# Drain-phase reordering of the pipelined post-LN kernel: steps around and after the last tile on GpSimd, ScalarE, VectorE and TensorE

A Trainium2 kernel in raw Bass, reviewed for correctness before it was run.

## The reference

~~~python
import numpy as np
import jax
import jax.numpy as jnp
def _softmax(x, axis=-1):
    return jax.nn.softmax(x, axis=axis)
def _gelu(x):
    return jax.nn.gelu(x, approximate=True)
def _silu(x):
    return jax.nn.silu(x)
def _sigmoid(x):
    return jax.nn.sigmoid(x)
def _layernorm(x, axis=-1, eps=1e-05):
    m = jnp.mean(x, axis=axis, keepdims=True)
    v = jnp.var(x, axis=axis, keepdims=True)
    return (x - m) / jnp.sqrt(v + eps)
def _scatter_add(tgt, idx, src, axis=0):
    return tgt.at[idx].add(src)
def _segment_sum(src, seg, n):
    return jax.ops.segment_sum(src, seg, n)
kernel_name = 'mk_seq_postln_d1_jaxref_r4_28171b'
def setup_inputs(seed: int=0):
    np.random.seed(seed)
    _w = jnp.asarray
    def _L0_attn_setup():
        import jax, jax.numpy as jnp
        import numpy as np
        ETA = 0.01
        ALPHA = 0.95
        THRESHOLD = 1.0
        B, S, IN, OUT = (4, 512, 512, 512)
        def _reference_tuple_inner(x, W, target_W, delta_W):
            y = jnp.einsum('bsi,oi->bso', x, W + delta_W)
            predicted = jnp.einsum('bsi,oi->bso', x, target_W)
            teach = y - predicted
            surprise = jnp.mean(jnp.linalg.norm(teach, axis=-1))
            denom = jnp.float32(B * S)
            delta = jnp.einsum('bso,bsi->oi', teach, x) / denom
            new_delta_W = jnp.where(surprise > THRESHOLD, ALPHA * delta_W + ETA * delta, delta_W)
            return (y, new_delta_W)
        key = jax.random.key(seed)
        k1, k2, k3, k4 = jax.random.split(key, 4)
        bound = 1.0 / np.sqrt(IN)
        x = jax.random.normal(k1, (B, S, IN), dtype=jnp.float32)
        W = jax.random.uniform(k2, (OUT, IN), jnp.float32, -bound, bound)
        target_W = jax.random.uniform(k3, (OUT, IN), jnp.float32, -bound, bound)
        delta_W = 0.01 * jax.random.normal(k4, (OUT, IN), dtype=jnp.float32)
        return {'x': x, 'W': W, 'target_W': target_W, 'delta_W': delta_W}
    _L0_attn_in = _L0_attn_setup()
    def _L0_ffn_setup():
        import jax, jax.numpy as jnp
        import numpy as np
        TARGET_SPARSITY = 0.9
        LN_EPS = 1e-05
        def ternary_quant(W):
            scale = jnp.mean(jnp.abs(W))
            q = jnp.clip(jnp.round(W / (scale + 1e-08)), -1.0, 1.0) * scale
            return W + jax.lax.stop_gradient(q - W)
        def layernorm(x, gamma, beta):
            mu = jnp.mean(x, axis=-1, keepdims=True)
            var = jnp.var(x, axis=-1, keepdims=True)
            return (x - mu) * jax.lax.rsqrt(var + LN_EPS) * gamma + beta
        key = jax.random.key(seed)
        ks = jax.random.split(key, 3)
        B, S, D, N = (4, 512, 512, 2048)
        x = jax.random.normal(ks[0], (B, S, D), dtype=jnp.float32)
        W_syn = jax.random.normal(ks[1], (N, D), dtype=jnp.float32) * (1.0 / np.sqrt(D))
        b_syn = jnp.zeros((N,), dtype=jnp.float32)
        W_out = jax.random.normal(ks[2], (D, N), dtype=jnp.float32) * (1.0 / np.sqrt(N))
        b_out = jnp.zeros((D,), dtype=jnp.float32)
        gamma = jnp.ones((D,), dtype=jnp.float32)
        beta = jnp.zeros((D,), dtype=jnp.float32)
        return {'x': x, 'W_syn': W_syn, 'b_syn': b_syn, 'W_out': W_out, 'b_out': b_out, 'gamma': gamma, 'beta': beta}
    _L0_ffn_in = _L0_ffn_setup()
    _d = {'L0_attn_x': _L0_attn_in['x'], 'L0_attn_W': _L0_attn_in['W'], 'L0_attn_target_W': _L0_attn_in['target_W'], 'L0_attn_delta_W': _L0_attn_in['delta_W'], 'L0_ffn_W_syn': _L0_ffn_in['W_syn'], 'L0_ffn_b_syn': _L0_ffn_in['b_syn'], 'L0_ffn_W_out': _L0_ffn_in['W_out'], 'L0_ffn_b_out': _L0_ffn_in['b_out'], 'L0_ffn_gamma': _L0_ffn_in['gamma'], 'L0_ffn_beta': _L0_ffn_in['beta']}
    _x0 = _d['L0_attn_x']
    _d['L0_attn_x'] = jax.random.normal(jax.random.fold_in(jax.random.key(seed), 1), (8, 512, 512), dtype=_x0.dtype)
    del _x0
    return _d
def reference(L0_attn_x, L0_attn_W, L0_attn_target_W, L0_attn_delta_W, L0_ffn_W_syn, L0_ffn_b_syn, L0_ffn_W_out, L0_ffn_b_out, L0_ffn_gamma, L0_ffn_beta):
    def _L0_attn_ref(x, W, target_W, delta_W):
        import jax, jax.numpy as jnp
        import numpy as np
        ETA = 0.01
        ALPHA = 0.95
        THRESHOLD = 1.0
        B, S, IN, OUT = (4, 512, 512, 512)
        def _reference_tuple_inner(x, W, target_W, delta_W):
            y = jnp.einsum('bsi,oi->bso', x, W + delta_W)
            predicted = jnp.einsum('bsi,oi->bso', x, target_W)
            teach = y - predicted
            surprise = jnp.mean(jnp.linalg.norm(teach, axis=-1))
            denom = jnp.float32(B * S)
            delta = jnp.einsum('bso,bsi->oi', teach, x) / denom
            new_delta_W = jnp.where(surprise > THRESHOLD, ALPHA * delta_W + ETA * delta, delta_W)
            return (y, new_delta_W)
        return _reference_tuple_inner(x, W, target_W, delta_W)[0]
    def _L0_ffn_ref(x, W_syn, b_syn, W_out, b_out, gamma, beta):
        import jax, jax.numpy as jnp
        import numpy as np
        TARGET_SPARSITY = 0.9
        LN_EPS = 1e-05
        def ternary_quant(W):
            scale = jnp.mean(jnp.abs(W))
            q = jnp.clip(jnp.round(W / (scale + 1e-08)), -1.0, 1.0) * scale
            return W + jax.lax.stop_gradient(q - W)
        def layernorm(x, gamma, beta):
            mu = jnp.mean(x, axis=-1, keepdims=True)
            var = jnp.var(x, axis=-1, keepdims=True)
            return (x - mu) * jax.lax.rsqrt(var + LN_EPS) * gamma + beta
        B, S, D = x.shape
        N = W_syn.shape[0]
        x_flat = x.reshape(-1, D)
        z = x_flat @ ternary_quant(W_syn).T + b_syn
        k = max(1, int(N * (1.0 - TARGET_SPARSITY)))
        topv, _ = jax.lax.top_k(z, k)
        thresh = topv[:, -1:]
        hidden = jnp.where(z >= thresh, jax.nn.relu(z), 0.0)
        out = hidden @ ternary_quant(W_out).T + b_out
        out = out.reshape(B, S, D)
        return layernorm(x + out, gamma, beta)
    x = L0_attn_x
    x = _layernorm(x + _L0_attn_ref(x, L0_attn_W, L0_attn_target_W, L0_attn_delta_W), axis=-1)
    x = _layernorm(x + _L0_ffn_ref(x, L0_ffn_W_syn, L0_ffn_b_syn, L0_ffn_W_out, L0_ffn_b_out, L0_ffn_gamma, L0_ffn_beta), axis=-1)
    return x
_drawn_inputs = setup_inputs
def setup_inputs(seed=0):
    import zlib
    import numpy as np
    out = dict(_drawn_inputs(seed))
    spreads = {'L0_ffn_b_syn': (0.0, 0.1),
     'L0_ffn_b_out': (0.0, 0.1),
     'L0_ffn_gamma': (1.0, 0.2),
     'L0_ffn_beta': (0.0, 0.1)}
    factors = {}
    for name, (base, spread) in spreads.items():
        noise = np.random.default_rng([zlib.crc32(name.encode()), seed]).standard_normal(out[name].shape)
        drawn = base * np.exp(spread * noise) if base else spread * noise
        out[name] = jnp.asarray(drawn.astype(out[name].dtype))
    for name, factor in factors.items():
        out[name] = (out[name] * factor).astype(out[name].dtype)
    return out
~~~

## The kernel before

This version passed the check below.

~~~python
import concourse.bass as bass
from concourse import mybir
from contextlib import ExitStack
FP32 = mybir.dt.float32
FP16 = mybir.dt.float16
I32 = mybir.dt.int32
ALU = mybir.AluOpType
ACT = mybir.ActivationFunctionType
AX = mybir.AxisListType.X
P = 128
TOK, D, N = 4096, 512, 2048
TILES = TOK // P
PAIRS = TILES // 2
KD = D // P
KN = N // P
QB = 4
HALF = N // 2
BANK = 512
TOPK = max(1, int(N * (1.0 - 0.9)))
LN_EPS = 1e-5
H_LIMIT = 16384.0
X_SCALE = 512.0
U_SCALE = X_SCALE * X_SCALE
VAR_EPS = LN_EPS * X_SCALE * X_SCALE
ROUNDS = 5
SPREAD = 1.2965
MIDDLE = TOPK - 4.5
SIGN_MID = 2 * MIDDLE - N
SLOPE = 0.9 / (2 * N * 0.1755)
DAMP = 0.4
GATE = 8.5
T_MIN = 1e-18
LOWEST = -3.0e38
L_SEL, L_MM3, L_LN2, L_OUT = 4, 5, 6, 7
A_LN1, A_MM1 = 2, 3
FIRST, LAST = -A_MM1, TILES - 1 + L_OUT
ZS, XS, OS, CS = 6, 9, 3, ROUNDS
def live(t):
    return 0 <= t < TILES
def upto(t):
    return min(max(t + 1, 0), TILES)
def postln_kernel(nc, x, xT, wT, dwT, w_synT, b_syn, w_outT, b_out, gamma, beta, out):
    ctx = ExitStack()
    with ctx:
        def sb(name, shape, dt=FP32):
            return ctx.enter_context(nc.sbuf_tensor(name, shape, dt))
        def pb(name, shape, dt=FP32):
            return ctx.enter_context(nc.psum_tensor(name, shape, dt))
        def sem(name):
            return ctx.enter_context(nc.semaphore(name))
        def wait(eng, s, value):
            if value > 0:
                eng.wait_ge(s, value)
        t_syn = sb("t_syn", [P, KD, N], FP16)
        t_out = sb("t_out", [P, KN, D], FP16)
        weff = sb("weff", [P, KD, D])
        bias_z = sb("bias_z", [P, N])
        vecs = sb("vecs", [P, 3, D])
        bout_s, gamma_s, beta_s = vecs[:, 0, :], vecs[:, 1, :], vecs[:, 2, :]
        ones = sb("ones", [P, P])
        place = sb("place", [P, 8])
        cst = sb("cst", [P, 4])
        xT_sb = sb("xT_sb", [P, 2, KD, 2 * P])
        x1s = sb("x1s", [P, XS, D])
        x1b = sb("x1b", [P, 2, D])
        x1g = sb("x1g", [P, 2, D])
        xh = sb("xh", [P, 2, 2, D], FP16)
        xhT = sb("xhT", [P, 2, 2 * KD, P], FP16)
        z_sb = sb("z_sb", [P, ZS, N])
        w_sb = sb("w_sb", [P, N])
        hh = sb("hh", [P, 2, 2, N], FP16)
        hT = sb("hT", [P, 2, 2, KN, P], FP16)
        junk = sb("junk", [P, 2, N], FP16)
        junk_ln = sb("junk_ln", [P, 3, D], FP16)
        y_sb = sb("y_sb", [P, 2, D])
        sums = sb("sums", [P, 2, 2])
        nmean = sb("nmean", [P, 2, 2])
        ss = sb("ss", [P, 2, 3])
        var = sb("var", [P, 2, 3])
        rs = sb("rs", [P, 2, 3])
        b3 = sb("b3", [P, 2])
        t_col = sb("t_col", [P, CS])
        ng = sb("ng", [P, CS])
        dev = sb("dev", [P, 2, CS])
        signs = sb("signs", [P, CS])
        tmp = sb("tmp", [P, 8, CS])
        start = sb("start", [P, 4])
        m8 = sb("m8", [P, 2, 8])
        pick = sb("pick", [P, 2, 8])
        thr = sb("thr", [P, 2])
        hit = sb("hit", [P, 2])
        ok = sb("ok", [P, 2])
        flag = sb("flag", [1, 1], I32)
        psyn = sb("psyn", [P, KD])
        nsyn = sb("nsyn", [P, KD])
        pout = sb("pout", [P, KD])
        wsum = sb("wsum", [P, KD])
        wmean = sb("wmean", [P, KD])
        part = sb("part", [P, 3])
        sc = sb("sc", [P, 16])
        bst = sb("bst", [P, KD, 6])
        bmv = sb("bmv", [P, 2])
        z_ps = pb("z_ps", [P, 2, HALF])
        u_ps = pb("u_ps", [P, BANK])
        o_ps = [pb(f"o_ps{k}", [P, BANK]) for k in range(OS)]
        neg = hT[:, 0, 0, :, :].rearrange("p k t -> p (k t)")
        syn_in = [z_sb[:, k, :] for k in range(KD)]
        out_in = [z_sb[:, KD + k, :] for k in range(2)] + \
                 [hh[:, k, :, :].rearrange("p h n -> p (h n)").bitcast(FP32) for k in range(2)]
        dw_in = w_sb[:, :].rearrange("p (k n) -> p k n", k=KD)
        ident = y_sb[:, 0, 0:P]
        x_loaded = [sem(f"x_loaded{j}") for j in range(2)]
        weff_loaded = sem("weff_loaded")
        syn_loaded = [sem(f"syn_loaded{k}") for k in range(KD)]
        out_loaded = [sem(f"out_loaded{k}") for k in range(KD)]
        vec_loaded = sem("vec_loaded")
        bsyn_loaded = sem("bsyn_loaded")
        stored = [sem(f"stored{j}") for j in range(2)]
        pool_setup = sem("pool_setup")
        consts_made = sem("consts_made")
        weff_added = sem("weff_added")
        weff_summed = sem("weff_summed")
        wmean_made = sem("wmean_made")
        weff_made = sem("weff_made")
        vecs_made = sem("vecs_made")
        abs_summed = sem("abs_summed")
        nnz_summed = sem("nnz_summed")
        part_summed = sem("part_summed")
        sums_ready = sem("sums_ready")
        scaled = sem("scaled")
        t_syn_made = sem("t_syn_made")
        t_out_made = sem("t_out_made")
        setup_step = sem("setup_step")
        sigma_var = sem("sigma_var")
        sigma_step = sem("sigma_step")
        u_ready = sem("u_ready")
        sq_done = [sem(f"sq_done{k}") for k in range(3)]
        neg_means = sem("neg_means")
        ln_var = sem("ln_var")
        rs_ready = sem("rs_ready")
        b3_ready = sem("b3_ready")
        x1_ready = sem("x1_ready")
        x_hi = sem("x_hi")
        x_lo = sem("x_lo")
        xT_done = [sem(f"xT_done{j}") for j in range(2)]
        z_ready = sem("z_ready")
        z_evac = sem("z_evac")
        t_reset = sem("t_reset")
        counted = sem("counted")
        update_step = sem("update_step")
        updated = sem("updated")
        masked = sem("masked")
        max8_done = sem("max8_done")
        thr_made = sem("thr_made")
        selected = sem("selected")
        flag_ready = sem("flag_ready")
        flag_read = sem("flag_read")
        h_made = sem("h_made")
        h_hi = sem("h_hi")
        h_lo = sem("h_lo")
        hiT = [sem(f"hiT{j}") for j in range(2)]
        loT = [sem(f"loT{j}") for j in range(2)]
        x1b_made = sem("x1b_made")
        x1g_made = sem("x1g_made")
        m3_done = sem("m3_done")
        r_made = sem("r_made")
        centred = sem("centred")
        v_made = sem("v_made")
        y_ready = sem("y_ready")
        def ln_no(s):
            return s + A_LN1 + 1
        def mean_no(s):
            return s - L_LN2 + 1
        def counts_to(s):
            return sum(upto(s - r) for r in range(ROUNDS))
        block = ctx.enter_context(nc.Block())
        @block.sync
        def _(sp):
            xT_v = xT.rearrange("(k p) t -> p k t", p=P)
            out_v = out.rearrange("(t p) d -> p t d", p=P)
            syn_v = w_synT.rearrange("(k p) n -> p k n", p=P)
            outw_v = w_outT.rearrange("(k p) d -> p k d", p=P)
            def load(pair):
                j = pair % 2
                wait(sp, u_ready, 2 * pair - 2)
                sp.dma_start(xT_sb[:, j, :, :], xT_v[:, :, pair * 2 * P:(pair + 1) * 2 * P]).then_inc(x_loaded[j], 16)
            for k in range(KD):
                sp.dma_start(syn_in[k], syn_v[:, k, :]).then_inc(syn_loaded[k], 16)
            sp.dma_start(weff[:, :, :], wT.rearrange("(k p) n -> p k n", p=P)).then_inc(weff_loaded, 16)
            sp.dma_start(dw_in, dwT.rearrange("(k p) n -> p k n", p=P)).then_inc(weff_loaded, 16)
            load(0)
            sp.dma_start(bias_z[:, :], b_syn.rearrange("(a n) -> a n", a=1).broadcast_to([P, N]))\
                .then_inc(bsyn_loaded, 16)
            for k, src in enumerate((b_out, gamma, beta)):
                sp.dma_start(vecs[:, k, :], src.rearrange("(a n) -> a n", a=1).broadcast_to([P, D])).then_inc(vec_loaded, 16)
            load(1)
            for k in range(KD):
                dst = out_in[k].rearrange("p (c d) -> p c d", d=D)
                sp.dma_start(dst, outw_v[:, QB * k:QB * (k + 1), :]).then_inc(out_loaded[k], 16)
            def transpose_x(t):
                j = t % 2
                sp.wait_ge(x_hi, t + 1)
                sp.wait_ge(x_lo, t + 1)
                wait(sp, z_ready, 2 * t - 2)
                sp.dma_start_transpose(out=xhT[:, j, :, :], in_=xh[:, j, :, :].rearrange("p h d -> p (h d)"))\
                    .then_inc(xT_done[j], 16)
            def transpose_hi(t):
                j = t % 2
                sp.wait_ge(h_hi, t + 1)
                wait(sp, m3_done, t - 1)
                sp.dma_start_transpose(out=hT[:, j, 0, :, :], in_=hh[:, j, 0, :]).then_inc(hiT[j], 16)
            def transpose_lo(t):
                j = t % 2
                sp.wait_ge(h_lo, t + 1)
                wait(sp, m3_done, t - 1)
                sp.dma_start_transpose(out=hT[:, j, 1, :, :], in_=hh[:, j, 1, :]).then_inc(loT[j], 16)
            def store(t):
                j = t % 2
                sp.wait_ge(y_ready, t + 1)
                sp.dma_start(out_v[:, t:t + 1, :], y_sb[:, j:j + 1, :]).then_inc(stored[j], 16)
            for s in range(FIRST, LAST + 1):
                if live(s - L_MM3):
                    transpose_lo(s - L_MM3)
                if s % 2 and 2 <= (s + 5) // 2 < PAIRS:
                    load((s + 5) // 2)
                if live(s + A_LN1):
                    transpose_x(s + A_LN1)
                if live(s - L_OUT):
                    store(s - L_OUT)
                if live(s - L_SEL):
                    transpose_hi(s - L_SEL)
            for j in range(2):
                sp.wait_ge(stored[j], 16 * (TILES // 2))
        @block.gpsimd
        def _(pool):
            g = nc.gpsimd
            made = 0
            for ap, value in ((ident, 0.0), (ones[:, :], 1.0), (cst[:, 0:3], -0.5), (cst[:, 3:4], 0.5),
                              (sums[:, :, :], 0.0), (ss[:, :, :], 0.0), (nmean[:, :, :], 0.0), (t_col[:, :], 0.0),
                              (ng[:, :], 0.0), (dev[:, :, :], 0.0), (signs[:, :], 0.0)):
                g.memset(ap, value).then_inc(pool_setup, 1)
                made += 1
            for k in range(8):
                g.memset(place[:, k:k + 1], float(N - 2 * (TOPK - 1 - k))).then_inc(pool_setup, 1)
                made += 1
            pool.wait_ge(pool_setup, made)
            g.affine_select(out=ident, in_=ident, compare_op=ALU.not_equal, fill=1.0, base=0,
                            pattern=[[-1, P]], channel_multiplier=1).then_inc(consts_made, 1)
            pool.wait_ge(consts_made, 1)
            pool.wait_ge(weff_loaded, 32)
            for k in range(KD):
                g.tensor_tensor(weff[:, k, :], weff[:, k, :], dw_in[:, k, :], ALU.add).then_inc(pool_setup, 1)
            for k in range(KD):
                pool.wait_ge(pool_setup, made + k + 1)
                g.tensor_tensor(weff[:, k, k * P:(k + 1) * P], weff[:, k, k * P:(k + 1) * P], ident, ALU.add)\
                    .then_inc(weff_added, 1)
            pool.wait_ge(weff_summed, KD)
            g.tensor_scalar(wmean[:, :], wsum[:, :], -1.0 / D, None, ALU.mult).then_inc(wmean_made, 1)
            pool.wait_ge(vec_loaded, 48)
            g.tensor_scalar(vecs[:, :, :], vecs[:, :, :], X_SCALE, None, ALU.mult).then_inc(vecs_made, 1)
            def sigma():
                pool.wait_ge(sigma_var, 1)
                g.tensor_tensor(start[:, 0:1], sc[:, 14:15], cst[:, 3:4], ALU.pow).then_inc(sigma_step, 1)
                pool.wait_ge(sigma_step, 1)
                g.tensor_scalar(start[:, 1:2], start[:, 0:1], SPREAD, bmv[:, 0:1], ALU.mult, ALU.add).then_inc(sigma_step, 1)
                g.tensor_scalar(start[:, 2:3], start[:, 0:1], -SLOPE, None, ALU.mult).then_inc(sigma_step, 1)
                pool.wait_ge(sigma_step, 3)
            def means(s):
                j, d, e = s % 2, s - L_LN2, s - L_OUT
                wait(pool, r_made, upto(d))
                wait(pool, v_made, upto(e))
                wait(pool, sq_done[1], upto(d - 2))
                wait(pool, sq_done[2], upto(e - 2))
                g.tensor_scalar(nmean[:, j, :], sums[:, j, :], -1.0 / D, None, ALU.mult).then_inc(neg_means, 1)
            def scales(s):
                j, a, d, e = s % 2, s + A_LN1, s - L_LN2, s - L_OUT
                wait(pool, sq_done[0], upto(a))
                wait(pool, sq_done[1], upto(d))
                wait(pool, sq_done[2], upto(e))
                g.tensor_scalar(var[:, j, :], ss[:, j, :], 1.0 / D, VAR_EPS, ALU.mult, ALU.add).then_inc(ln_var, 1)
                pool.wait_ge(ln_var, ln_no(s))
                g.tensor_tensor(rs[:, j, :], var[:, j, :], cst[:, 0:3], ALU.pow).then_inc(rs_ready, 1)
                if live(e):
                    pool.wait_ge(rs_ready, ln_no(s))
                    g.tensor_tensor(b3[:, j:j + 1], nmean[:, j, 1:2], rs[:, j, 2:3], ALU.mult).then_inc(b3_ready, 1)
            def add_bout(t):
                pool.wait_ge(x1_ready, t + 1)
                wait(pool, r_made, t - 1)
                g.tensor_tensor(x1b[:, t % 2, :], x1s[:, t % XS, :], bout_s, ALU.add).then_inc(x1b_made, 1)
            def add_beta(t):
                wait(pool, v_made, t - 1)
                g.tensor_tensor(x1g[:, t % 2, :], x1s[:, t % XS, :], beta_s, ALU.add).then_inc(x1g_made, 1)
            steps_made = [0]
            def step(ins):
                steps_made[0] += 1
                ins.then_inc(update_step, 1)
                return steps_made[0]
            def update(s):
                new, old = dev[:, s % 2, :], dev[:, (s + 1) % 2, :]
                q = [tmp[:, k, :] for k in range(8)]
                pool.wait_ge(counted, counts_to(s - 1))
                wait(pool, selected, upto(s - L_SEL - 1))
                made_dev = step(g.tensor_scalar(new, signs[:, :], SIGN_MID, None, ALU.add))
                pool.wait_ge(update_step, made_dev)
                crossed = step(g.tensor_tensor(q[0], new, old, ALU.mult))
                squared = step(g.tensor_tensor(q[1], new, new, ALU.mult))
                pool.wait_ge(update_step, crossed)
                damp = step(g.tensor_scalar(q[2], q[0], 0.0, -DAMP, ALU.is_lt, ALU.mult))
                pool.wait_ge(update_step, squared)
                far = step(g.tensor_scalar(q[3], q[1], GATE ** 2, None, ALU.is_gt))
                pool.wait_ge(update_step, damp)
                less = step(g.tensor_tensor(q[4], q[2], ng[:, :], ALU.mult))
                pool.wait_ge(update_step, far)
                moved = step(g.tensor_tensor(q[5], q[3], new, ALU.mult))
                pool.wait_ge(update_step, less)
                slope = step(g.tensor_tensor(ng[:, :], ng[:, :], q[4], ALU.add))
                pool.wait_ge(update_step, max(slope, moved))
                by = step(g.tensor_tensor(q[6], q[5], ng[:, :], ALU.mult))
                pool.wait_ge(update_step, by)
                at = step(g.tensor_tensor(q[7], t_col[:, :], q[6], ALU.add))
                pool.wait_ge(update_step, at)
                g.tensor_scalar(t_col[:, :], q[7], T_MIN, None, ALU.max).then_inc(updated, 1)
                pool.wait_ge(updated, s)
            def reset(t):
                c = t % CS
                step(g.tensor_copy(t_col[:, c:c + 1], start[:, 1:2]))
                step(g.tensor_copy(ng[:, c:c + 1], start[:, 2:3]))
                last = step(g.memset(dev[:, t % 2, c:c + 1], 0.0))
                pool.wait_ge(update_step, last)
            for s in range(FIRST, LAST + 1):
                if s == 0:
                    sigma()
                if 1 <= s <= TILES + ROUNDS - 2:
                    update(s)
                if live(s):
                    reset(s)
                if live(s + A_LN1) or live(s - L_LN2) or live(s - L_OUT):
                    scales(s)
                l, d = s + 1 - L_MM3, s + 1 - L_LN2
                if live(s - L_SEL):
                    pool.wait_ge(h_made, s - L_SEL + 1)
                if live(l):
                    if l == 0:
                        pool.wait_ge(vecs_made, 1)
                    add_bout(l)
                if live(d):
                    add_beta(d)
                if live(d) or live(d - 1):
                    means(s + 1)
        @block.scalar
        def _(act):
            a_ = nc.scalar
            for k in range(KD):
                act.wait_ge(syn_loaded[k], 16)
                wait(act, abs_summed, k - 1)
                a_.activation(junk[:, k % 2, :], syn_in[k], ACT.Abs, accum_out=psyn[:, k:k + 1]).then_inc(abs_summed, 1)
            for k in range(KD):
                act.wait_ge(weff_added, k + 1)
                a_.activation(weff[:, k, :], weff[:, k, :], ACT.Identity, scale=U_SCALE, accum_out=wsum[:, k:k + 1])\
                    .then_inc(weff_summed, 1)
            act.wait_ge(wmean_made, 1)
            for k in range(KD):
                a_.activation(weff[:, k, :], weff[:, k, :], ACT.Identity, bias=wmean[:, k:k + 1]).then_inc(weff_made, 1)
            def sum_out(k):
                act.wait_ge(out_loaded[k], 16)
                act.wait_ge(nnz_summed, KD)
                act.wait_ge(abs_summed, KD + k - 1)
                a_.activation(junk[:, k % 2, :], out_in[k], ACT.Abs, accum_out=pout[:, k:k + 1]).then_inc(abs_summed, 1)
            def sum_nnz(k):
                act.wait_ge(t_syn_made, k + 1)
                act.wait_ge(abs_summed, KD)
                wait(act, nnz_summed, k - 1)
                a_.activation(junk[:, k % 2, :], t_syn[:, k, :], ACT.Square, accum_out=nsyn[:, k:k + 1])\
                    .then_inc(nnz_summed, 1)
            def square1(s, t):
                act.wait_ge(u_ready, t + 1)
                wait(act, ln_var, ln_no(s - 2))
                wait(act, sq_done[0], t)
                a_.activation(junk_ln[:, 0, :], u_ps[:, :], ACT.Square, scale=1.0 / X_SCALE,
                              accum_out=ss[:, s % 2, 0:1]).then_inc(sq_done[0], 1)
            def square2(s, t):
                act.wait_ge(neg_means, mean_no(s))
                act.wait_ge(r_made, t + 1)
                wait(act, ln_var, ln_no(s - 2))
                wait(act, sq_done[1], t)
                a_.activation(junk_ln[:, 1, :], o_ps[t % OS][:, :], ACT.Square, bias=nmean[:, s % 2, 0:1],
                              accum_out=ss[:, s % 2, 1:2]).then_inc(sq_done[1], 1)
            def square3(s, t):
                act.wait_ge(neg_means, mean_no(s))
                act.wait_ge(v_made, t + 1)
                wait(act, ln_var, ln_no(s - 2))
                wait(act, sq_done[2], t)
                a_.activation(junk_ln[:, 2, :], o_ps[t % OS][:, :], ACT.Square, bias=nmean[:, s % 2, 1:2],
                              accum_out=ss[:, s % 2, 2:3]).then_inc(sq_done[2], 1)
            done = [0]
            def count(t, r):
                if r == 0:
                    act.wait_ge(z_evac, 2 * t + 2)
                    wait(act, updated, t)
                    bias = start[:, 1:2]
                else:
                    act.wait_ge(updated, t + r)
                    bias = t_col[:, t % CS:t % CS + 1]
                if t == 0 and r == 0:
                    act.wait_ge(sigma_step, 3)
                    act.wait_ge(abs_summed, 2 * KD)
                wait(act, counted, done[0] - 1)
                a_.activation(junk[:, done[0] % 2, :], z_sb[:, t % ZS, :], ACT.Sign, bias=bias,
                              scale=-1.0, accum_out=signs[:, t % CS:t % CS + 1]).then_inc(counted, 1)
                done[0] += 1
            def ln1_out(s, t):
                act.wait_ge(rs_ready, ln_no(s))
                wait(act, x1g_made, t - XS + 1)
                a_.activation(x1s[:, t % XS, :], u_ps[:, :], ACT.Copy, scale=rs[:, s % 2, 0:1]).then_inc(x1_ready, 1)
            def hi_x(t):
                act.wait_ge(x1_ready, t + 1)
                wait(act, xT_done[t % 2], 16 * (t // 2))
                a_.activation(xh[:, t % 2, 0, :], x1s[:, t % XS, :], ACT.Copy).then_inc(x_hi, 1)
            def ln3_out(s, t):
                act.wait_ge(b3_ready, t + 1)
                wait(act, stored[t % 2], 16 * (t // 2))
                a_.activation(y_sb[:, t % 2, :], o_ps[t % OS][:, :], ACT.Identity, bias=b3[:, s % 2:s % 2 + 1],
                              scale=rs[:, s % 2, 2:3]).then_inc(y_ready, 1)
            def hi_h(t):
                act.wait_ge(h_made, t + 1)
                wait(act, h_lo, t - 1)
                wait(act, hiT[t % 2], 16 * (t // 2))
                a_.activation(hh[:, t % 2, 0, :], z_sb[:, t % ZS, :], ACT.Copy).then_inc(h_hi, 1)
            for s in range(FIRST, LAST + 1):
                m, f, n = s, s - L_SEL, s + 1
                if live(f):
                    count(f, 4)
                if live(s - 3):
                    count(s - 3, 3)
                if live(s + A_LN1):
                    ln1_out(s, s + A_LN1)
                    hi_x(s + A_LN1)
                if live(s - L_OUT):
                    ln3_out(s, s - L_OUT)
                if live(s - 2):
                    count(s - 2, 2)
                if live(s - 1):
                    count(s - 1, 1)
                if live(f):
                    hi_h(f)
                if s == -1:
                    for k in range(KD):
                        sum_nnz(k)
                    for k in range(KD):
                        sum_out(k)
                if live(m):
                    count(m, 0)
                if live(n + A_LN1):
                    square1(n, n + A_LN1)
                if live(n - L_LN2):
                    square2(n, n - L_LN2)
                if live(n - L_OUT):
                    square3(n, n - L_OUT)
        @block.vector
        def _(dve):
            v = nc.vector
            nstep = [0]
            def link(ins):
                nstep[0] += 1
                ins.then_inc(setup_step, 1)
                dve.wait_ge(setup_step, nstep[0])
            def ternary(dst, src, hi, lo, done, k):
                wait(dve, done, k)
                link(v.tensor_scalar(neg, src, lo, None, ALU.is_lt))
                v.scalar_tensor_tensor(dst, src, hi, neg, ALU.is_gt, ALU.subtract).then_inc(done, 1)
            def scaling():
                dve.wait_ge(bsyn_loaded, 16)
                link(v.tensor_reduce(sc[:, 3:4], bias_z[:, :], AX, ALU.max))
                link(v.tensor_scalar(sc[:, 3:4], sc[:, 3:4], 0.0, None, ALU.max))
                link(v.scalar_tensor_tensor(sc[:, 4:5], sc[:, 0:1], float(D), sc[:, 3:4], ALU.mult, ALU.add))
                link(v.tensor_scalar(sc[:, 4:5], sc[:, 4:5], 1e-20, None, ALU.max))
                link(v.tensor_scalar(sc[:, 5:6].bitcast(I32), sc[:, 4:5].bitcast(I32), 0x7F800000, None,
                                     ALU.bitwise_and))
                link(v.reciprocal(sc[:, 6:7], sc[:, 5:6]))
                link(v.tensor_scalar(sc[:, 6:7], sc[:, 6:7], H_LIMIT, None, ALU.mult))
                link(v.tensor_scalar(bias_z[:, :], bias_z[:, :], sc[:, 6:7], None, ALU.mult))
                link(v.tensor_scalar(sc[:, 7:8], sc[:, 0:1], sc[:, 6:7], 1.0 / X_SCALE, ALU.mult, ALU.mult))
            def spread():
                for k in range(KD):
                    v.bn_stats(bst[:, k, :], bias_z[:, k * BANK:(k + 1) * BANK]).then_inc(setup_step, 1)
                    nstep[0] += 1
                dve.wait_ge(setup_step, nstep[0])
                link(v.bn_aggr(bmv[:, :], bst[:, :, :]))
                dve.wait_ge(sums_ready, 2)
                link(v.tensor_reduce(sc[:, 12:13], o_ps[1][:, 0:KD], AX, ALU.add))
                link(v.tensor_scalar(sc[:, 13:14], sc[:, 7:8], sc[:, 7:8], X_SCALE * X_SCALE / N, ALU.mult, ALU.mult))
                v.scalar_tensor_tensor(sc[:, 14:15], sc[:, 12:13], sc[:, 13:14], bmv[:, 1:2], ALU.mult, ALU.add)\
                    .then_inc(sigma_var, 1)
            def out_part():
                dve.wait_ge(abs_summed, 2 * KD)
                v.tensor_reduce(part[:, 1:2], pout[:, :], AX, ALU.add).then_inc(part_summed, 1)
            def out_scale():
                dve.wait_ge(sums_ready, 3)
                link(v.tensor_scalar(sc[:, 8:9], o_ps[2][:, 0:1], 1.0 / (N * D), None, ALU.mult))
                link(v.tensor_scalar(sc[:, 9:10], sc[:, 8:9], 1e-8, 0.5, ALU.add, ALU.mult))
                link(v.tensor_scalar(sc[:, 10:11], sc[:, 9:10], -1.0, None, ALU.mult))
                link(v.tensor_scalar(sc[:, 11:12], sc[:, 5:6], sc[:, 8:9], X_SCALE / H_LIMIT, ALU.mult, ALU.mult))
            def out_weights(k):
                ternary(t_out[:, QB * k:QB * (k + 1), :].rearrange("p c d -> p (c d)"), out_in[k],
                        sc[:, 9:10], sc[:, 10:11], t_out_made, k)
            def lo_h(t):
                j = t % 2
                dve.wait_ge(h_hi, t + 1)
                wait(dve, loT[j], 16 * (t // 2))
                v.tensor_tensor(hh[:, j, 1, :], z_sb[:, t % ZS, :], hh[:, j, 0, :], ALU.subtract).then_inc(h_lo, 1)
            def below(t):
                dve.wait_ge(updated, t + ROUNDS - 1)
                wait(dve, max8_done, t)
                z = z_sb[:, t % ZS, :]
                v.scalar_tensor_tensor(w_sb[:, :], z, t_col[:, t % CS:t % CS + 1], z, ALU.is_le, ALU.mult)\
                    .then_inc(masked, 1)
            def top8(t):
                dve.wait_ge(masked, t + 1)
                v.max(out=m8[:, t % 2, :], in_=w_sb[:, :]).then_inc(max8_done, 1)
            def select(t):
                j, c = t % 2, t % CS
                dve.wait_ge(max8_done, t + 1)
                dve.wait_ge(counted, counts_to(t + L_SEL - 1) + 1)
                v.tensor_scalar(pick[:, j, :], place[:, :], signs[:, c:c + 1], None, ALU.is_equal, ALU.add,
                                accum_out=hit[:, j:j + 1]).then_inc(thr_made, 1)
                dve.wait_ge(thr_made, 2 * t + 1)
                v.scalar_tensor_tensor(ok[:, j:j + 1], m8[:, j, 0:1], t_col[:, c:c + 1], hit[:, j:j + 1],
                                       ALU.is_lt, ALU.mult).then_inc(selected, 1)
                v.scalar_tensor_tensor(pick[:, j, :], place[:, :], signs[:, c:c + 1], m8[:, j, :],
                                       ALU.is_equal, ALU.mult, accum_out=thr[:, j:j + 1]).then_inc(thr_made, 1)
            def evac(t, c):
                dve.wait_ge(z_ready, 2 * t + c + 1)
                if c == 0:
                    wait(dve, h_lo, t - ZS + 1)
                v.scalar_tensor_tensor(z_sb[:, t % ZS, c * HALF:(c + 1) * HALF], z_ps[:, c, :], sc[:, 7:8],
                                       bias_z[:, c * HALF:(c + 1) * HALF], ALU.mult, ALU.add).then_inc(z_evac, 1)
            def lo_x(t):
                j = t % 2
                dve.wait_ge(x_hi, t + 1)
                wait(dve, xT_done[j], 16 * (t // 2))
                v.tensor_tensor(xh[:, j, 1, :], x1s[:, t % XS, :], xh[:, j, 0, :], ALU.subtract).then_inc(x_lo, 1)
            def general(t):
                j = t % 2
                dve.wait_ge(flag_ready, t + 1)
                v.tensor_copy(flag[:, :], z_ps[0:1, 0, 0:1]).then_inc(flag_read, 1)
                dve.wait_ge(flag_read, t + 1)
                good = dve.value_load(flag[0:1, 0:1], min_val=0, max_val=P)
                with dve.If(good != P):
                    v.tensor_copy(w_sb[:, :], z_sb[:, t % ZS, :])
                    dve.drain()
                    full, last = divmod(TOPK - 1, 8)
                    with dve.Fori(0, full):
                        v.max(out=m8[:, j, :], in_=w_sb[:, :])
                        dve.drain()
                        v.match_replace(out=w_sb[:, :], in_to_replace=m8[:, j, :], in_values=w_sb[:, :],
                                        imm_value=LOWEST)
                        dve.drain()
                    v.max(out=m8[:, j, :], in_=w_sb[:, :])
                    dve.drain()
                    v.tensor_scalar(thr[:, j:j + 1], m8[:, j, last:last + 1], 0.0, None, ALU.max)
                    dve.drain()
            def hidden(t):
                dve.wait_ge(thr_made, 2 * t + 2)
                z = z_sb[:, t % ZS, :]
                v.scalar_tensor_tensor(z, z, thr[:, t % 2:t % 2 + 1], z, ALU.is_ge, ALU.mult).then_inc(h_made, 1)
            def centre(s, t):
                dve.wait_ge(rs_ready, ln_no(s))
                v.scalar_tensor_tensor(o_ps[t % OS][:, :], o_ps[t % OS][:, :], nmean[:, s % 2, 0:1], gamma_s,
                                       ALU.add, ALU.mult).then_inc(centred, 1)
            def add_v(s, t):
                dve.wait_ge(centred, t + 1)
                dve.wait_ge(x1g_made, t + 1)
                wait(dve, neg_means, mean_no(s - 1))
                v.scalar_tensor_tensor(o_ps[t % OS][:, :], o_ps[t % OS][:, :], rs[:, s % 2, 1:2], x1g[:, t % 2, :],
                                       ALU.mult, ALU.add, accum_out=sums[:, (s + 1) % 2, 1:2]).then_inc(v_made, 1)
            def add_r(s, t):
                dve.wait_ge(m3_done, t + 1)
                dve.wait_ge(x1b_made, t + 1)
                wait(dve, neg_means, mean_no(s - 1))
                v.scalar_tensor_tensor(o_ps[t % OS][:, :], o_ps[t % OS][:, :], sc[:, 11:12], x1b[:, t % 2, :],
                                       ALU.mult, ALU.add, accum_out=sums[:, (s + 1) % 2, 0:1]).then_inc(r_made, 1)
            dve.wait_ge(abs_summed, KD)
            v.tensor_reduce(part[:, 0:1], psyn[:, :], AX, ALU.add).then_inc(part_summed, 1)
            dve.wait_ge(sums_ready, 1)
            link(v.tensor_scalar(sc[:, 0:1], o_ps[0][:, 0:1], 1.0 / (N * D), None, ALU.mult))
            link(v.tensor_scalar(sc[:, 1:2], sc[:, 0:1], 1e-8, 0.5, ALU.add, ALU.mult))
            link(v.tensor_scalar(sc[:, 2:3], sc[:, 1:2], -1.0, None, ALU.mult))
            for k in range(KD):
                ternary(t_syn[:, k, :], syn_in[k], sc[:, 1:2], sc[:, 2:3], t_syn_made, k)
                if k == KD - 2:
                    lo_x(0)
            for s in range(FIRST, LAST + 1):
                m, f, l, d = s, s - L_SEL, s - L_MM3, s - L_LN2
                if live(l):
                    lo_h(l)
                if s == 0:
                    scaling()
                if live(m):
                    evac(m, 0)
                    evac(m, 1)
                if s == 0:
                    spread()
                    out_part()
                if live(f):
                    below(f)
                    top8(f)
                    select(f)
                if live(s + A_LN1) and s + A_LN1 > 0:
                    lo_x(s + A_LN1)
                if s == 1:
                    out_scale()
                    out_weights(0)
                    out_weights(1)
                if s in (2, 3):
                    out_weights(s)
                if live(f):
                    general(f)
                    hidden(f)
                if live(d):
                    centre(s, d)
                    add_v(s, d)
                if live(l):
                    add_r(s, l)
        @block.tensor
        def _(pe):
            mm = nc.tensor.matmul
            def mm1(t):
                j = (t // 2) % 2
                pe.wait_ge(x_loaded[j], 16 * (t // 4 + 1))
                wait(pe, x1_ready, t)
                for k in range(KD):
                    last = mm(u_ps[:, :], xT_sb[:, j, k, (t % 2) * P:(t % 2 + 1) * P], weff[:, k, :],
                              start=k == 0, stop=k == KD - 1)
                last.then_inc(u_ready, 1)
            def mm2(t, c):
                j = t % 2
                if c == 0:
                    pe.wait_ge(xT_done[j], 16 * (t // 2 + 1))
                    wait(pe, flag_read, t - L_SEL)
                wait(pe, z_evac, 2 * t + c - 1)
                for k in range(KD):
                    for h in range(2):
                        for b in range(HALF // BANK):
                            n0 = c * HALF + b * BANK
                            last = mm(z_ps[:, c, b * BANK:(b + 1) * BANK], xhT[:, j, h * KD + k, :],
                                      t_syn[:, k, n0:n0 + BANK], start=k == 0 and h == 0,
                                      stop=k == KD - 1 and h == 1)
                last.then_inc(z_ready, 1)
            def mm3_hi(t):
                j = t % 2
                pe.wait_ge(hiT[j], 16 * (t // 2 + 1))
                wait(pe, y_ready, t - OS + 1)
                for c in range(KN):
                    mm(o_ps[t % OS][:, :], hT[:, j, 0, c, :], t_out[:, c, :], start=c == 0, stop=False)
            def mm3_lo(t):
                j = t % 2
                pe.wait_ge(loT[j], 16 * (t // 2 + 1))
                for c in range(KN):
                    last = mm(o_ps[t % OS][:, :], hT[:, j, 1, c, :], t_out[:, c, :], start=False, stop=c == KN - 1)
                last.then_inc(m3_done, 1)
            def flags(s, t):
                pe.wait_ge(selected, t + 1)
                pe.wait_ge(z_evac, 2 * upto(s))
                wait(pe, flag_read, t)
                mm(z_ps[0:1, 0, 0:1], ones[:, 0:1], ok[:, t % 2:t % 2 + 1], start=True, stop=True).then_inc(flag_ready, 1)
            def total(dst, src, n):
                pe.wait_ge(part_summed if n != 2 else nnz_summed, (1, KD, 2)[n - 1])
                mm(dst, ones[:, :], src, start=True, stop=True).then_inc(sums_ready, 1)
            pe.wait_ge(consts_made, 1)
            total(o_ps[0][:, 0:1], part[:, 0:1], 1)
            pe.wait_ge(weff_made, KD)
            for s in range(FIRST, LAST + 1):
                f, l, n = s - L_SEL, s - L_MM3, s + 1
                if live(l):
                    if l == 0:
                        pe.wait_ge(t_out_made, KD)
                    mm3_hi(l)
                    mm3_lo(l)
                if live(f):
                    flags(s, f)
                if live(s + A_MM1):
                    mm1(s + A_MM1)
                if live(n):
                    if n == 0:
                        pe.wait_ge(t_syn_made, KD)
                    mm2(n, 0)
                    mm2(n, 1)
                if n == 0:
                    total(o_ps[1][:, 0:KD], nsyn[:, :], 2)
                if n == 1:
                    total(o_ps[2][:, 0:1], part[:, 1:2], 3)
_INS = ["x", "xT", "wT", "dwT", "w_synT", "b_syn", "w_outT", "b_out", "gamma", "beta"]
def kernel(L0_attn_x, L0_attn_W, L0_attn_target_W, L0_attn_delta_W, L0_ffn_W_syn, L0_ffn_b_syn, L0_ffn_W_out,
           L0_ffn_b_out, L0_ffn_gamma, L0_ffn_beta):
    import numpy as np
    import concourse.bacc as bacc
    from concourse.bass_utils import run_bass_kernel_spmd
    x = np.asarray(L0_attn_x)
    shape = x.shape
    x = x.reshape(TOK, D)
    host = {"x": x, "xT": x.T, "wT": np.asarray(L0_attn_W).T, "dwT": np.asarray(L0_attn_delta_W).T,
            "w_synT": np.asarray(L0_ffn_W_syn).T, "b_syn": np.asarray(L0_ffn_b_syn),
            "w_outT": np.asarray(L0_ffn_W_out).T, "b_out": np.asarray(L0_ffn_b_out),
            "gamma": np.asarray(L0_ffn_gamma), "beta": np.asarray(L0_ffn_beta)}
    nc = bacc.Bacc("TRN2", target_bir_lowering=False, num_devices=1)
    arrays, args = {}, []
    for name in _INS:
        a = np.ascontiguousarray(host[name])
        arrays[f"in_{name}"] = a
        args.append(nc.dram_tensor(f"in_{name}", a.shape, mybir.dt.from_np(a.dtype), kind="ExternalInput").ap())
    args.append(nc.dram_tensor("out_y", (TOK, D), FP32, kind="ExternalOutput").ap())
    postln_kernel(nc, *args)
    r = run_bass_kernel_spmd(nc, [arrays], core_ids=[0])
    return r.results[0]["out_y"].reshape(shape)
~~~

## The change

Once no new tiles enter the pipeline, the steady-state instruction order leaves engines waiting on each other. The change gives the drain steps their own order. GpSimd runs the threshold update for the next step early, ScalarE runs its counts before the layer-norm squares and outputs, VectorE starts the mask before the low-half split, and TensorE issues the flag matmul ahead of the third matmul. The arithmetic and the steady-state steps are meant to stay as they were.

~~~diff
--- before.py
+++ after.py
@@ -329,12 +329,14 @@
                 pool.wait_ge(update_step, last)
             for s in range(FIRST, LAST + 1):
                 if s == 0:
                     sigma()
-                if 1 <= s <= TILES + ROUNDS - 2:
+                if 1 <= s < TILES:
                     update(s)
                 if live(s):
                     reset(s)
+                if TILES <= s + 1 <= TILES + ROUNDS - 2:
+                    update(s + 1)
                 if live(s + A_LN1) or live(s - L_LN2) or live(s - L_OUT):
                     scales(s)
                 l, d = s + 1 - L_MM3, s + 1 - L_LN2
                 if live(s - L_SEL):
@@ -425,8 +427,15 @@
                 act.wait_ge(h_made, t + 1)
                 wait(act, h_lo, t - 1)
                 wait(act, hiT[t % 2], 16 * (t // 2))
                 a_.activation(hh[:, t % 2, 0, :], z_sb[:, t % ZS, :], ACT.Copy).then_inc(h_hi, 1)
+            def squares(s):
+                if live(s + A_LN1):
+                    square1(s, s + A_LN1)
+                if live(s - L_LN2):
+                    square2(s, s - L_LN2)
+                if live(s - L_OUT):
+                    square3(s, s - L_OUT)
             for s in range(FIRST, LAST + 1):
                 m, f, n = s, s - L_SEL, s + 1
                 if live(f):
                     count(f, 4)
@@ -434,14 +443,18 @@
                     count(s - 3, 3)
                 if live(s + A_LN1):
                     ln1_out(s, s + A_LN1)
                     hi_x(s + A_LN1)
-                if live(s - L_OUT):
+                if live(s - L_OUT) and s < TILES:
                     ln3_out(s, s - L_OUT)
                 if live(s - 2):
                     count(s - 2, 2)
                 if live(s - 1):
                     count(s - 1, 1)
+                if s >= TILES:
+                    squares(s)
+                    if live(s - L_OUT):
+                        ln3_out(s, s - L_OUT)
                 if live(f):
                     hi_h(f)
                 if s == -1:
                     for k in range(KD):
@@ -449,14 +462,10 @@
                     for k in range(KD):
                         sum_out(k)
                 if live(m):
                     count(m, 0)
-                if live(n + A_LN1):
-                    square1(n, n + A_LN1)
-                if live(n - L_LN2):
-                    square2(n, n - L_LN2)
-                if live(n - L_OUT):
-                    square3(n, n - L_OUT)
+                if n < TILES:
+                    squares(n)
         @block.vector
         def _(dve):
             v = nc.vector
             nstep = [0]
@@ -588,9 +597,9 @@
             for k in range(KD):
                 ternary(t_syn[:, k, :], syn_in[k], sc[:, 1:2], sc[:, 2:3], t_syn_made, k)
                 if k == KD - 2:
                     lo_x(0)
-            for s in range(FIRST, LAST + 1):
+            for s in range(FIRST, TILES):
                 m, f, l, d = s, s - L_SEL, s - L_MM3, s - L_LN2
                 if live(l):
                     lo_h(l)
                 if s == 0:
@@ -620,8 +629,24 @@
                     centre(s, d)
                     add_v(s, d)
                 if live(l):
                     add_r(s, l)
+            for s in range(TILES, LAST + 1):
+                f, l, d = s - L_SEL, s - L_MM3, s - L_LN2
+                if live(f):
+                    below(f)
+                if live(l):
+                    lo_h(l)
+                if live(f):
+                    top8(f)
+                    select(f)
+                    general(f)
+                    hidden(f)
+                if live(d):
+                    centre(s, d)
+                    add_v(s, d)
+                if live(l):
+                    add_r(s, l)
         @block.tensor
         def _(pe):
             mm = nc.tensor.matmul
             def mm1(t):
@@ -670,14 +695,16 @@
             total(o_ps[0][:, 0:1], part[:, 0:1], 1)
             pe.wait_ge(weff_made, KD)
             for s in range(FIRST, LAST + 1):
                 f, l, n = s - L_SEL, s - L_MM3, s + 1
+                if live(f) and s >= TILES:
+                    flags(s, f)
                 if live(l):
                     if l == 0:
                         pe.wait_ge(t_out_made, KD)
                     mm3_hi(l)
                     mm3_lo(l)
-                if live(f):
+                if live(f) and s < TILES:
                     flags(s, f)
                 if live(s + A_MM1):
                     mm1(s + A_MM1)
                 if live(n):
~~~

## The check

The check is the build for the chip, then a run in the instruction-level simulator with its race detector on. The run must end, and the outputs must be finite and agree with the reference within bounds. The ways it can end:

A. it passes
B. a data race: two accesses to the same memory (SBUF, PSUM or DRAM) that nothing orders, a PSUM bank conflict among them
C. a semaphore race: a wait that different increments can meet, or an increment or clear that is not ordered with a wait and can change what the wait sees
D. deadlock or hang: instructions wait on each other for ever, whether the build finds the cycle, the simulator stops, or the run times out
E. NaN or inf turns up in an output or on the way
F. wrong values: finite, but they differ from the reference by more than the check allows
G. a read of memory that was never written or still holds another tile's data, or an access out of bounds
H. the build refuses the kernel: no space, an operand or instruction that the hardware rules do not allow, or a check of the builder such as low-precision accumulation
I. the chip stops the program with an error

## The review, before the run

The arithmetic, operands and tile shapes are untouched, so the risk is in the order of blocking waits. Each engine's stream runs in order: the Trainium skill (PSUM page) says the ScalarE, VectorE and GpSimdE queues are strict FIFO. A wait therefore holds everything written after it.

**GpSimd against ScalarE at the hand-over (least trusted place).** Updates 1..31 stay at the head of their own step. Updates 32..35 move to steps 31..34, placed after `reset(s)` and before `scales(s)`. ScalarE, VectorE and TensorE switch to the tail order at `s >= TILES`, which is step 32. GpSimd therefore switches one step earlier, so step 31 needs working out.

- GpSimd, step 31: `update(31)`, `reset(31)`, `update(32)`, then `scales(31)`.
- `update(32)` begins with `pool.wait_ge(counted, counts_to(s - 1))`. `counts_to(31)` = 32+31+30+29+28 = 150.
- ScalarE enters step 31 with `counts_to(30)` = 31+30+29+28+27 = 145 counts done.
- It runs `count(27, 4)` and `count(28, 3)`, reaching 147. `ln1_out` is not live for tile 33.
- `if live(s - L_OUT) and s < TILES` holds (24 is live, 31 < 32), so `ln3_out(31, 24)` comes next.
- `ln3_out` waits `act.wait_ge(b3_ready, t + 1)`, which is 25.
- `b3_ready` rises once per `scales` with `e = s - L_OUT` live. `scales(7)` gives 1, `scales(30)` gives 24 and `scales(31)` gives 25.

So GpSimd waits for count 150 before `scales(31)`. ScalarE waits for `scales(31)` before `count(29, 2)`, `count(30, 1)` and `count(31, 0)`, the three missing counts. Nothing else increments `counted` or `b3_ready`, so the cycle cannot be broken.

In the old order `scales(31)` came before `update(32)`, so ScalarE could go on.

**Other engines once this happens.** VectorE finishes `hidden(27)` and stops in `centre(31, 25)`, which waits for `rs_ready` 34, also from `scales(31)`. TensorE stops at `flags(32, 28)`, which waits for `selected` 29. Sync is left waiting on `h_lo`, `h_hi` and `y_ready`. The stores never reach `16 * (TILES // 2)`.

**Later tail steps.** At step 32 ScalarE runs counts 4, 3, 2 and 1 before `squares(32)` and `ln3_out(32, 25)`, and `count(32, 0)` does not exist. `update(33)` can then finish before `scales(32)`. Steps 33 and 34 work the same way. Only step 31 mixes the old ScalarE order with the new GpSimd order.

**Checked and found safe.**
- `update(32)` also waits for `selected` ≥ 28. `select(27)` precedes `centre(31, 25)` on VectorE, so that wait is met.
- `squares(n)` for n ≤ 31 sits where the three calls sat before. `squares(s)` from 32 on covers each later tile once, so `sq_done` totals are unchanged.
- `reset(31)` still precedes `update(32)`, so `t_col`, `ng` and `dev` keep their order.
- In the tail, `below(f)` ahead of `lo_h(l)` touches `w_sb` and a different `z_sb` slot. `lo_h(27)` needs only `hi_h(27)` from step 31.
- `flags` ahead of `mm3` writes `z_ps`, still guarded by `z_evac`, `selected` and `flag_read`. `mm3` uses `o_ps`, guarded by `y_ready`.
- `w_sb` reuse is still ordered by `max8_done`.
- Instruction forms, dtypes and allocations are unchanged, so the build rules and numerics are not at new risk.
- Everything before step 31 is the earlier, passing order, so no race, NaN or unwritten read should be reported before the stall.

The fix would be to keep `update(32)` after `scales(31)`, or to put step 31's counts before `ln3_out(31, 24)`.

Chances: A 3%, B 1%, C 1%, D 93%, E 0.5%, F 0.5%, G 0.5%, H 0.5%, I 0%.

Forecast: D.

## The result

The version deadlocked.

~~~text
DeadlockException: Deadlock detected!
simulate(): machine quiescent with 6 timeline(s) still parked — deadlock:
  core 0 I-1873: parked on SemWait { wait: SyncWait { sync_type: semaphore, id: 148, ant_name: Some("counted"), wait_mode: sem_ge_imm, wait_value: Some(150), wait_reg: None }, receive_overhead_ns: 8 }
  core 0 I-3355: parked on SemWait { wait: SyncWait { sync_type: semaphore, id: 139, ant_name: Some("b3_ready"), wait_mode: sem_ge_imm, wait_value: Some(25), wait_reg: None }, receive_overhead_ns: 4 }
  core 0 I-429: parked on SemWait { wait: SyncWait { sync_type: semaphore, id: 170, ant_name: Some("y_ready"), wait_mode: sem_ge_imm, wait_value: Some(25), wait_reg: None }, receive_overhead_ns: 0 }
  core 0 I-5453: parked on SemWait { wait: SyncWait { sync_type: semaphore, id: 138, ant_name: Some("rs_ready"), wait_mode: sem_ge_imm, wait_value: Some(34), wait_reg: None }, receive_overhead_ns: 7 }
  core 0 I-5456: parked on DeviceAcquire { device: Engine { engine: DVE, component: WAIT_STAGE }, role: OTHER, parts: DeviceParts { mask: 65535, mode: 0 } }
  core 0 I-8120: parked on SemWait { wait: SyncWait { sync_type: semaphore, id: 154, ant_name: Some("selected"), wait_mode: sem_ge_imm, wait_value: Some(29), wait_reg: None }, receive_overhead_ns: 12 }
  Core 0: PL waits for ACT, ACT waits for PL.
  The program has branches, so an instruction said to be still to come may never run.
  Core 0: PL is stuck at I-1873 (EventSemaphore, just before kernel.py:303): counted (Sem148) is 147 and must be >= 150. ACT I-3359 (Activation, kernel.py:410) would add 1, but comes 3 instructions after I-3355, where ACT is stuck; 12 more instructions would add to it.
  Core 0: ACT is stuck at I-3355 (EventSemaphore, just before kernel.py:424): b3_ready (Sem139) is 24 and must be >= 25. PL I-1902 (TensorTensor, kernel.py:285) would add 1, but comes 16 instructions after I-1873, where PL is stuck; 7 more instructions would add to it.
  Core 0: DVE is stuck at I-5453 (TensorScalarPtr, kernel.py:577): rs_ready (Sem138) is 33 and must be >= 34. PL I-1900 (TensorTensor, kernel.py:282) would add 1, but comes 15 instructions after I-1873, where PL is stuck; 7 more instructions would add to it.
  Core 0: SP is stuck at I-429 (DMACopy, kernel.py:220): y_ready (Sem170) is 24 and must be >= 25. ACT I-3356 (Activation, kernel.py:424) would add 1, but comes 1 instruction after I-3355, where ACT is stuck; 7 more instructions would add to it.
[cut]
~~~

## The repair

A later version passed the same check. Against the failing version:

~~~diff
--- before.py
+++ after.py
@@ -334,10 +334,12 @@
                     update(s)
                 if live(s):
                     reset(s)
-                if TILES <= s + 1 <= TILES + ROUNDS - 2:
+                if TILES < s + 1 <= TILES + ROUNDS - 2:
                     update(s + 1)
                 if live(s + A_LN1) or live(s - L_LN2) or live(s - L_OUT):
                     scales(s)
+                if s + 1 == TILES:
+                    update(s + 1)
                 l, d = s + 1 - L_MM3, s + 1 - L_LN2
                 if live(s - L_SEL):
                     pool.wait_ge(h_made, s - L_SEL + 1)
~~~

## Which parts matter

Each of these was run through the same check:

- only the part of the repair at lines 337 to 337 (from `if TILES <= s + 1 <= TILES + ROUNDS - 2:`) of the failing version: deadlocked, as before
- only the part of the repair at lines 341 to 341 (from `l, d = s + 1 - L_MM3, s + 1 - L_LN2`) of the failing version: deadlocked, as before

## Why

**The lines.** In the failing version GpSimd calls `update(s + 1)` early, under `if TILES <= s + 1 <= TILES + ROUNDS - 2:`, before `scales(s)`. With `TILES` = 32 this first fires at s = 31. ScalarE moves `ln3_out` behind its counts only at `s >= TILES`, so at step 31 `ln3_out` still stands in its steady-state place; the one change there is that `squares(32)` has moved from the end of that step into step 32. The two halves of the reordering begin one step apart.

**Code order at step 31.**
- GpSimd: `update(31)`, `reset(31)`, `update(32)`, `scales(31)`.
- ScalarE: `count(27, 4)`, `count(28, 3)`, `ln3_out(31, 24)`, `count(29, 2)`, `count(30, 1)`, `hi_h(27)`, `count(31, 0)`.

**The arithmetic.**
- `update(32)` begins with `pool.wait_ge(counted, counts_to(s - 1))`. `counts_to(31)` is 32+31+30+29+28 = 150.
- ScalarE enters the step with `counts_to(30)` = 145 counts done. Its first two calls bring that to 147, the value the tool reports.
- The next call, `ln3_out(31, 24)`, has `act.wait_ge(b3_ready, t + 1)`, which is 25.
- `scales` raises `b3_ready` once for each live `s - L_OUT`, starting at `scales(7)`. `scales(30)` brings it to 24, and only `scales(31)` brings it to 25.

GpSimd's wait for 150 stands before `scales(31)`. ScalarE's wait for `scales(31)` stands before the three missing counts. Each engine therefore holds what the other needs: "PL waits for ACT, ACT waits for PL." The totals agree too. There are 160 counts in all, so 13 remain, which the tool gives as one instruction plus "12 more".

**The other stuck engines** follow from this pair.
- VectorE stops in `centre(31, 25)`, which needs `rs_ready` at 34, also from `scales(31)`.
- Sync stops in `store(24)`, which needs `y_ready` at 25.
- `selected` ≥ 29 fits TensorE at `flags(32, 28)`.

**The repair.** Its two hunks together move one call.
- `if TILES < s + 1 <= TILES + ROUNDS - 2:` drops `update(32)` from its place before `scales(31)`.
- `if s + 1 == TILES: update(s + 1)` puts it back after `scales(31)`.

`scales(31)` needs squares that ScalarE issues at the end of step 30. It can therefore run, raise `b3_ready` to 25 and release `ln3_out(31, 24)`. The three counts follow, since each needs `updated` at no more than 31. `counted` reaches 150 and `update(32)` proceeds.

This cures the fault. No wait is weakened or dropped; the cycle in program order is gone. `update` and `scales` share no tile, so the swap costs no data dependency.

**Neither hunk is enough alone, by the runs of parts.**
- With only the new call after `scales`, the early call at s = 31 remains. The same cycle is met before the second call is reached.
- With only the narrowed condition, `update(32)` is never issued and `updated` stays at 31. By the code, `count(28, 4)` at step 32 then waits for 32 while `update(33)` waits for `counts_to(32)` = 154.

The run says "deadlocked, as before" for both. Where each one stopped is not shown, so those positions are read from the code.

**What has nothing to do with it.** The early `update(s + 1)` at steps 32 to 34, the late `ln3_out` and `squares`, the VectorE tail loop and the early `flags` all remain in the version that passed.

## On a chip

It would hang on a chip too: two in-order engines hold blocking semaphore waits that only instructions behind the other's wait can satisfy. This rests on the code and on the Trainium skill, "Debugging Trainium Hangs", which names an unsatisfiable set of semaphore waits as a cause of kernel hangs; a chip run was not run.

## The review in hindsight

The review was right in letter and cause. The deciding step was to notice that "GpSimd therefore switches one step earlier" and then to work out step 31 alone. It counted 145 + 2 = 147 against the 150 needed, and `b3_ready` at 24 against 25. Those are the numbers the tool printed, and the `rs_ready` 34 and `selected` 29 waits were named correctly as well. Its claim that steps 32 to 34 work agrees with the repaired version, which keeps them.

There is one real flaw, off the main path. The review says "Sync is left waiting on h_lo, h_hi and y_ready." Sync is an in-order stream and parks at one wait. At step 31 `transpose_lo(26)` comes first and its `h_lo` wait of 27 is already met, so Sync stops at `store(24)` with `y_ready` at 25, as the tool shows.

Of the two fixes it offered, the first is the repair that passed. The second, putting step 31's counts before `ln3_out(31, 24)`, was not run.

## What to carry to other kernels

When a software pipeline gets a separate drain order, list for each engine the first step at which the new order applies, and trace every step where one engine is on the new order and another still on the old. Moving a blocking wait earlier in an in-order stream also delays everything behind it, so check that no instruction behind the wait is needed by the engine that must satisfy it before it can do so, directly or through other engines. Do this with real semaphore values at the boundary step: here steps 32 to 34 were sound and step 31 alone closed the cycle.
